# A change to a kernel

A Trainium2 kernel in raw Bass. Each change is traced through the code before it is run; then its result is given, and at the end why.

## The inputs

From the reference program:

~~~python
kernel_name = 'mk_cond_resid_d4_seqx_r8_238b59'
~~~

The reference program's inputs, by name, type and shape:

~~~text
x: float32 [8, 128, 512]
itok_B_0_7: int32 [8]
itok_B_2_6: int32 [8]
itok_B_0_15: int32 [8]
itok_Bx16_0_63: int32 [8, 16]
itok_B_207_1644: int32 [8]
L0_cond_W: float32 [512, 512]
L0_cond_Wr: float32 [8, 512]
L0_cond_A: float32 [8, 16, 512]
L0_cond_B: float32 [8, 512, 16]
L1_cond_W_gate: float32 [1376, 512]
L1_cond_W_up: float32 [1376, 512]
L1_cond_W_down: float32 [512, 1376]
L1_cond_A_gate: float32 [1, 16, 16, 512]
L1_cond_B_gate: float32 [1, 16, 1376, 16]
L1_cond_A_up: float32 [1, 16, 16, 512]
L1_cond_B_up: float32 [1, 16, 1376, 16]
L1_cond_A_down: float32 [1, 16, 16, 1376]
L1_cond_B_down: float32 [1, 16, 512, 16]
L2_cond_weight: float32 [16, 512, 512]
L3_cond_Wq: float32 [4096, 512]
L3_cond_Wk: float32 [1024, 512]
L3_cond_Wv: float32 [1024, 512]
L3_cond_Wo: float32 [512, 4096]
L3_cond_q_norm_w: float32 [128]
L3_cond_k_norm_w: float32 [128]
L3_cond_k_cache: float32 [64, 32, 8, 128]
L3_cond_v_cache: float32 [64, 32, 8, 128]
~~~

## The kernel

This version passes the check below. Parts that the changes do not touch are left out, as marked.

~~~python
import math
from contextlib import ExitStack
import concourse.bass as bass
from concourse import mybir
ALU = mybir.AluOpType
ACT = mybir.ActivationFunctionType
AX = mybir.AxisListType
F32 = mybir.dt.float32
F32R = mybir.dt.float32r
F16 = mybir.dt.float16
BF16 = mybir.dt.bfloat16
I32 = mybir.dt.int32
P = 128
NB, T, D = 8, 128, 512
NT = NB * T
HALF = NT // 2
KD = D // P
E, R = 8, 16
# ... lines 19 to 21 left out
HK, REP, DH = 8, 4, 128
PAGE, NPAGE = 32, 16
CACHED = PAGE * NPAGE
KEYS = CACHED + T
KT = KEYS // P
HB = 2
BLOCKS = HK // HB
STEPS = BLOCKS * NB
GROUPS = STEPS * HB
# ... lines 31 to 38 left out
def build(nc, a, out, x3_dram, turn_dram):
    ds = bass.ds
# ... lines 41 to 67 left out
    kc = [kv.take(f"kc{i}", [P, NPAGE, HB, PAGE]) for i in range(2)]
    vc = [kv.take(f"vc{i}", [P, CACHED // P, HB * DH]) for i in range(2)]
# ... lines 70 to 84 left out
    ident = small.take("ident", [P, P])
# ... lines 86 to 91 left out
    ids = small.take("ids", [1, 2 * NB + NB * NPAGE], I32)
# ... lines 93 to 106 left out
    prob = [ar.take(f"prob{i}", [P, REP, KEYS]) for i in range(2)]
# ... lines 108 to 122 left out
    vn_h, vn_l = ([ov.take(f"vn_{n}{i}", [P, HB, DH], F32R) for i in range(2)] for n in "hl")
    ov = Region(r_xb, 16 * KB)
    k_h, k_l = ([ov.take(f"k_{n}{i}", [P, NPAGE, PAGE], F32R) for i in range(2)] for n in "hl")
    v_h, v_l = ([ov.take(f"v_{n}{i}", [P, CACHED // P, DH], F32R) for i in range(2)] for n in "hl")
# ... lines 127 to 162 left out
    with ExitStack() as ctx:
        ps = ctx.enter_context(nc.psum_tensor("ps", [P, 8, 512], F32))
        s_ps = ps[:, 0:4, :].rearrange("p (s b) n -> p s (b n)", s=2)
        PT, OB, PJ = (4, 5), 6, 7
        def sem(name):
            return ctx.enter_context(nc.semaphore(name))
# ... lines 169 to 174 left out
        k_loaded, v_loaded = ([sem(f"{n}_loaded{i}") for i in range(2)] for n in "kv")
# ... lines 176 to 191 left out
        kc_high, kc_low, vc_high, vc_low = sem("kc_high"), sem("kc_low"), sem("vc_high"), sem("vc_low")
        vn_high, vn_low, q_low = sem("vn_high"), sem("vn_low"), sem("q_low")
        kv_projected, q_projected = sem("kv_projected"), sem("q_projected")
        squared, ms_ready, rstd_ready = sem("squared"), sem("ms_ready"), sem("rstd_ready")
        k_raw_ready, q_raw_ready, k_read, k_roped, q_sine, q_roped = sem("k_raw_ready"), sem("q_raw_ready"), sem("k_read"), sem("k_roped"), sem("q_sine"), sem("q_roped")
        q_cosine = sem("q_cosine")
        k_turned, k_taken, q_turned, q_taken = sem("k_turned"), sem("k_taken"), sem("q_turned"), sem("q_taken")
        scored, masked, exp_done, rden_ready, prob_ready = (
            sem("scored"), sem("masked"), sem("exp_done"), sem("rden_ready"), sem("prob_ready"))
        pt_full, pt_high, pt_low, pv_done = sem("pt_full"), sem("pt_high"), sem("pt_low"), sem("pv_done")
        o_taken, out_projected, out_added = sem("o_taken"), sem("out_projected"), sem("out_added")
        def wait(eng, s, v):
            if not (isinstance(v, int) and v <= 0):
                eng.wait_ge(s, v)
        def settle(eng, n):
            if not isinstance(n, int):
                eng.sem_inc(passed)
        def over_steps(eng, step):
            step(0, 0, False)
            step(1, 1, False)
            with eng.Fori(1, STEPS // 2 - 1) as c:
                step(2 * c, 0, False)
                step(2 * c + 1, 1, False)
            step(STEPS - 2, 0, False)
            step(STEPS - 1, 1, True)
        def over_hidden(eng, tile):
            tile(0, 0)
            tile(1, 1)
            with eng.Fori(1, FT // 2) as c:
# ... lines 221 to 223 left out
        def over_batches(eng, batch):
            batch(0, 0)
            batch(1, 1)
# ... lines 227 to 232 stand in the diff
            sp.dma_start(ids[:], a["ids"]).then_inc(rows_loaded, 16)
            sp.dma_start(xa[:], a["x"]).then_inc(x_loaded, 16)
            for dst, name in ((wr, "wr"), (a0, "a0"), (w0, "w0"), (b0, "b0")):
                sp.dma_start(dst[:], a[name]).then_inc(l0_loaded, 16)
            sp.wait_ge(rows_loaded, 16)
            for b in range(NB):
                row = sp.value_load(ids[0:1, b:b + 1], min_val=0, max_val=15)
                for name, dst in a_raw.items():
                    sp.dma_start(dst[:, b], a[name][ds(row, 1)].rearrange("o p k r -> (o p) k r")).then_inc(lora_loaded, 16)
                for dst, name in ((b_gate, "b_gate"), (b_up, "b_up"), (b_down, "b_down")):
                    sp.dma_start(dst[b * R:(b + 1) * R, :],
                                 a[name][ds(row, 1)].rearrange("o r f -> (o r) f")).then_inc(lora_loaded, 16)
            def load_gu(f, par):
                wait(sp, up_done, 2 * f - 2)
                sp.dma_start(w_gu[par][:], a["w_gu"][ds(f, 1)].rearrange("o p g k n -> (o p) g k n")
# ... lines 248 to 254 left out
            with sp.Fori(1, FT // 2) as c:
# ... lines 256 to 264 left out
            def load_w2(b, par):
                wait(sp, l2_out, b - 1)
                sp.wait_ge(rows_loaded, 16)
# ... lines 268 to 276 stand in the diff
            def load_step(m, par):
                wait(sp, q_projected, 2 * m - 2)
                settle(sp, m)
                wait(sp, q_roped, 2 * m - 2)
                settle(sp, m)
# ... lines 282 to 300 stand in the diff
                sp.wait_ge(w3_loaded, 48 * k)
                wait(sp, out_projected, 16 * (k - 1))
                load_w3(k)
                with sp.Fori(4 * (k - 1) + 1, 4 * k + 1 if k < BLOCKS - 1 else STEPS // 2) as c:
                    load_step(2 * c, 0)
                    load_step(2 * c + 1, 1)
            sp.wait_ge(out_added, GROUPS)
# ... lines 308 to 310 left out
        def _(pool):
# ... lines 312 to 323 left out
            pool.memset(ident[:], 0.0).then_inc(pool_step, 1)
            pool.wait_ge(pool_step, 1)
            pool.affine_select(out=ident[:], in_=ident[:], compare_op=ALU.not_equal, fill=1.0, base=0,
# ... lines 327 to 332 left out
            def b_slices(f, par):
                wait(pool, up_done, 2 * f - 2)
                pool.tensor_copy(b_now[par][:, 0], b_gate[:, ds(f * P, P)])
                pool.tensor_copy(b_now[par][:, 1], b_up[:, ds(f * P, P)]).then_inc(slice_ready, 1)
# ... lines 337 to 342 left out
            def rstd_k(m):
                pool.wait_ge(squared, 10 * m + 2)
                wait(pool, rstd_ready, 3 * m)
                settle(pool, m)
                pool.tensor_scalar(ms[:, 0:HB], ss_k[:], 1.0 / DH, EPS, ALU.mult, ALU.add).then_inc(ms_ready, 1)
                pool.wait_ge(ms_ready, 5 * m + 1)
                pool.tensor_tensor(rs_k[:], ms[:, 0:HB], neghalf[:, 0:HB], ALU.pow).then_inc(rstd_ready, 1)
            def rstd_q(m, s):
                pool.wait_ge(squared, 10 * m + 6 + 4 * s)
                pool.wait_ge(rstd_ready, 3 * m + 1 + s)
                if s == 0 or not isinstance(m, int) or m > 0:
                    wait(pool, masked, 8 * m + 4 * s - 4)
                settle(pool, m)
                pool.tensor_scalar(ms[:], ss_q[:, s], 1.0, DH * EPS, ALU.mult, ALU.add).then_inc(ms_ready, 1)
                pool.wait_ge(ms_ready, 5 * m + 2 + 2 * s)
                pool.tensor_tensor(ms[:], ms[:], neghalf[:], ALU.pow).then_inc(ms_ready, 1)
                pool.wait_ge(ms_ready, 5 * m + 3 + 2 * s)
                settle(pool, m)
                pool.tensor_scalar(rs_q[:, s], ms[:], -1.0, 1.0, ALU.mult, ALU.mult).then_inc(rstd_ready, 1)
            def sine_q(m, par, s):
                pool.wait_ge(q_raw_ready, 2 * m + s + 1)
                wait(pool, q_roped, 2 * m + s)
                settle(pool, m)
                pool.tensor_tensor(part_s[:], q_raw[:], turn[par][:, 1:2, :].to_broadcast([P, REP, DH]), ALU.mult
                                   ).then_inc(q_sine, 1)
            def scale_probs(j, s, h):
                pool.wait_ge(rden_ready, 4 * j + h + 1)
                settle(pool, j)
                pool.tensor_scalar(prob[s][:, h], prob[s][:, h], rden[:, s, h:h + 1], 1.0, ALU.mult, ALU.mult
                                   ).then_inc(prob_ready, 1)
            def low_k(m, par, s):
                pool.wait_ge(kc_high, 2 * m + s + 1)
                wait(pool, scored, 8 * m + 4 * s - 4)
                pool.tensor_tensor(k_l[s][:], kc[par][:, :, s, :], k_h[s][:].bitcast(F32), ALU.subtract).then_inc(kc_low, 1)
            def low_v(m, par, s):
                pool.wait_ge(vc_high, 2 * m + s + 1)
                wait(pool, pv_done, KT * (2 * m + s - 1))
                pool.tensor_tensor(v_l[s][:], vc[par][:, :, s * DH:(s + 1) * DH], v_h[s][:].bitcast(F32), ALU.subtract
                                   ).then_inc(vc_low, 1)
            low_k(0, 0, 0)
            low_k(0, 0, 1)
            low_v(0, 0, 0)
            rstd_k(0)
            sine_q(0, 0, 0)
# ... lines 387 to 414 stand in the diff
            pe.wait_ge(x_loaded, 16)
            pe.wait_ge(l0_loaded, 64)
            for b in range(NB):
                for k in range(KD):
                    mm = pe.matmul(ps[:, 6, b * E:(b + 1) * E], xa[:, k, b * T:(b + 1) * T], wr[:, k],
                                   start=k == 0, stop=k == KD - 1)
            mm.then_inc(logits_ready, 1)
            for hf in range(2):
                for k in range(KD):
                    mm = pe.matmul(ps[:, hf], a0[:, k], xa[:, k, hf * HALF:(hf + 1) * HALF],
                                   start=k == 0, stop=k == KD - 1)
                mm.then_inc(h0_ready, 1)
            pe.wait_ge(gates_ready, 1)
            pe.wait_ge(consts_ready, 1)
            for hf in range(2):
                for b in range(4 * hf, 4 * hf + 4):
                    mm = pe.transpose(ps[:, 2 + hf, b % 4 * T:(b % 4 + 1) * T], gate_x[:, b], ident[:])
                mm.then_inc(gate_t, 1)
# ... lines 433 to 444 left out
            for w, bank in ((a_gate, 4), (a_up, 6)):
                for hf in range(2):
                    for k in range(KD):
                        mm = pe.matmul(ps[:, bank + hf], w[:, k], xb[:, k, hf * HALF:(hf + 1) * HALF],
                                       start=k == 0, stop=k == KD - 1)
                    mm.then_inc(t_full, 1)
# ... lines 451 to 464 left out
            for hf in range(2):
                for f in range(FT):
                    mm = pe.matmul(ps[:, 4 + hf], a_down[:, f], act[:, f, hf * HALF:(hf + 1) * HALF],
                                   start=f == 0, stop=f == FT - 1)
                mm.then_inc(td_full, 1)
# ... lines 470 to 481 left out
            def adapter(b, par):
                pe.wait_ge(w2_loaded[par], 16 * (b // 2 + 1))
                wait(pe, x3_summed, b - 1)
                for o in range(KD):
                    for k in range(KD):
                        mm = pe.matmul(ps[:, 4 + par, o * T:(o + 1) * T], w2[par][:, k, o * P:(o + 1) * P],
                                       xa[:, k, ds(b * T, T)], start=k == 0, stop=k == KD - 1)
                mm.then_inc(l2_out, 1)
            def turn_x(b, par):
                pe.wait_ge(x3_summed, b + 1)
                wait(pe, acc_ready, b - 1)
                for k in range(KD):
                    mm = pe.transpose(ps[:, 6 + par, k * P:(k + 1) * P], x_sum[par][:, k], ident[:])
                mm.then_inc(x3_turned, 1)
# ... lines 496 to 498 left out
            over_batches(pe, layer2)
            pe.wait_ge(acc_ready, NB)
            def project_kv(m, par):
# ... lines 502 to 535 stand in the diff
                    mm = pe.transpose(ps[:, PJ, h * T:(h + 1) * T], q_rot[:, h], ident[:])
                mm.then_inc(q_turned, 1)
            def score(j, m, par, s, h):
                if h == 0:
                    pe.wait_ge(q_low, j + 1)
                    pe.wait_ge(kc_low, j + 1)
                wait(pe, exp_done, 4 * j + h - 1)
                slot = h % 2
                to = s_ps[:, slot, 0:CACHED]
                pe.matmul(to, q_h[s][:, h], k_h[s][:].rearrange("p j t -> p (j t)"), start=True, stop=False)
                pe.matmul(to, q_h[s][:, h], k_l[s][:].rearrange("p j t -> p (j t)"), start=False, stop=False)
                pe.matmul(to, q_l[s][:, h], k_h[s][:].rearrange("p j t -> p (j t)"), start=False, stop=True)
# ... lines 548 to 637 stand in the diff
                act_e.wait_ge(angle_ready, i + 1)
                act_e.activation(trig[:, i], red[:], ACT.Sin).then_inc(sin_ready, 1)
            act_e.wait_ge(tables_ready, 2)
# ... lines 641 to 654 left out
            def keep_x(b, par):
                act_e.wait_ge(x3_summed, b + 1)
                act_e.dma_start(x3_dram[ds(b, 1)].rearrange("o p k t -> (o p) k t"), x_sum[par][:]).then_inc(x3_stored[par], 16)
                act_e.wait_ge(x3_turned, b + 1)
                act_e.copy(acc[:, ds(b, 1), :].rearrange("p o n -> p (o n)"), ps[:, 6 + par]).then_inc(acc_ready, 1)
            over_batches(act_e, keep_x)
            def square(done, src, heads, dst):
                for h in range(heads):
                    wait(act_e, squared, done + h - 1)
# ... lines 664 to 670 stand in the diff
                act_e.wait_ge(k_raw_ready, m + 1)
                square(10 * m, k_raw, HB, ss_k[:])
            def take_raw_q(m, s):
                act_e.wait_ge(q_projected, 2 * m + s + 1)
                wait(act_e, q_roped, 2 * m + s)
                act_e.copy(q_raw[:], ps[:, PJ]).then_inc(q_raw_ready, 1)
            def square_q(m, s):
                act_e.wait_ge(q_raw_ready, 2 * m + s + 1)
                square(10 * m + 2 + 4 * s, q_raw, REP, ss_q[:, s])
            def take_k(m, par):
                act_e.wait_ge(k_turned, m + 1)
                wait(act_e, scored, 8 * m - 8)
                act_e.copy(k_new[par][:], ps[:, PJ, 0:HB * T]).then_inc(k_taken, 1)
            def take_q(m, s):
                act_e.wait_ge(q_turned, 2 * m + s + 1)
                wait(act_e, scored, 8 * m + 4 * s - 4)
                act_e.copy(q_h[s][:], ps[:, PJ])
                act_e.copy(q_t[s][:], ps[:, PJ]).then_inc(q_taken, 1)
            def exp_scores(j, s, h):
                act_e.wait_ge(masked, 4 * j + h + 1)
                if h == 0:
                    wait(act_e, pt_full, KT * (j - 1))
                act_e.activation(prob[s][:, h], s_ps[:, h % 2, 0:KEYS], ACT.Exp, bias=negmax[:, s, h:h + 1], scale=-1.0,
                                 accum_out=den[:, s, h:h + 1]).then_inc(exp_done, 1)
            def high_probs(i, s, t):
                act_e.wait_ge(pt_full, KT * i + t + 1)
                wait(act_e, pv_done, KT * i + t - 1)
                act_e.copy(pt_h[(s + t) % 2][:], ps[:, PT[(s + t) % 2]]).then_inc(pt_high, 1)
            def high_k(m, par, s):
                act_e.wait_ge(k_loaded[par], 16 * NPAGE * (m // 2 + 1))
                wait(act_e, scored, 8 * m + 4 * s - 4)
                act_e.copy(k_h[s][:], kc[par][:, :, s, :]).then_inc(kc_high, 1)
            def high_v(m, par, s):
                act_e.wait_ge(v_loaded[par], 16 * NPAGE * (m // 2 + 1))
                wait(act_e, pv_done, KT * (2 * m + s - 1))
# ... lines 706 to 763 stand in the diff
            count = [0]
            def link(ins):
# ... lines 766 to 802 left out
            for src, top, one in ((logit, top1, one1), (less, top2, one2)):
# ... lines 804 to 808 left out
                if one is one1:
# ... lines 810 to 827 left out
            for hf in range(2):
                for o in range(KD):
                    n = KD * hf + o
                    dve.wait_ge(l0_out, n + 1)
                    half = slice(hf * HALF, (hf + 1) * HALF)
                    dve.tensor_tensor(xb[:, o, half], xa[:, o, half], ps[:, 4 + n % 2], ALU.add).then_inc(x1_ready, 1)
            def own_rows(dst, bank, hf, done):
                dve.tensor_tensor(dst[:, hf * HALF:(hf + 1) * HALF].rearrange("p (b t) -> p b t", t=T),
                                  ps[:, bank].rearrange("p (b t) -> p b t", t=T),
                                  own[:, 4 * hf:4 * hf + 4].unsqueeze(2).to_broadcast([P, 4, T]), ALU.mult
# ... lines 838 to 842 left out
            def gated(f, par):
                for hf in range(2):
# ... lines 845 to 853 left out
                    dve.tensor_tensor(act[:, ds(f, 1), hf * HALF:(hf + 1) * HALF].rearrange("p o n -> p (o n)"),
# ... lines 855 to 859 left out
            for o in range(KD):
                for hf in range(2):
                    n = 2 * o + hf
                    dve.wait_ge(l1_out, n + 1)
                    half = slice(hf * HALF, (hf + 1) * HALF)
                    dve.tensor_tensor(xa[:, o, half], xb[:, o, half], ps[:, n % 4], ALU.add).then_inc(x2_ready, 1)
            dve.wait_ge(x2_ready, 2 * KD)
            def add_adapter(b, par):
# ... lines 868 to 870 left out
                dve.tensor_tensor(x_sum[par][:], xa[:, :, ds(b * T, T)],
                                  ps[:, 4 + par].rearrange("p (k t) -> p k t", t=T), ALU.add).then_inc(x3_summed, 1)
            over_batches(dve, add_adapter)
            def set_mask(m, par):
                dve.tensor_scalar(mask[par][:, 0:CACHED], iota[:], len_f[:, ds(m % NB, 1)], NEG, ALU.is_ge, ALU.mult
                                  ).then_inc(mask_ready, 1)
# ... lines 877 to 883 stand in the diff
                dve.wait_ge(q_taken, 2 * m + s + 1)
                wait(dve, scored, 8 * m + 4 * s - 4)
                dve.tensor_tensor(q_l[s][:], q_t[s][:], q_h[s][:].bitcast(F32), ALU.subtract).then_inc(q_low, 1)
            def rotate_k(m, par):
                dve.wait_ge(k_raw_ready, m + 1)
# ... lines 889 to 891 left out
                for h in range(HB):
                    for part, f in ((part_ck, 2), (part_sk, 3)):
                        last = dve.scalar_tensor_tensor(
                            out=part[:, h], in0=k_raw[:, h], scalar=rs_k[:, h:h + 1],
                            in1=turn[par][:, f], op0=ALU.mult, op1=ALU.mult)
                last.then_inc(k_read, 1)
# ... lines 898 to 909 stand in the diff
                dve.tensor_tensor(q_rot[:, :, 64:128], part_c[:, :, 64:128], part_s[:, :, 0:64], ALU.add).then_inc(q_roped, 1)
            def mask_scores(j, m, par, s, h):
                if h == 0:
                    dve.wait_ge(rstd_ready, 3 * m + 2 + s)
                if h == 0 and s == 0:
                    dve.wait_ge(mask_ready, m + 1)
                dve.wait_ge(scored, 4 * j + h + 1)
                settle(dve, j)
                x = s_ps[:, h % 2, 0:KEYS]
                dve.tensor_tensor_reduce(x, x, mask[par][:], rs_q[:, s, h:h + 1], 3.4e38, ALU.add, ALU.min,
                                         negmax[:, s, h:h + 1]).then_inc(masked, 1)
            def invert_sum(j, s, h):
                dve.wait_ge(exp_done, 4 * j + h + 1)
                dve.reciprocal(rden[:, s, h:h + 1], den[:, s, h:h + 1]).then_inc(rden_ready, 1)
            def low_probs(i, s, t):
                dve.wait_ge(pt_high, KT * i + t + 1)
                wait(dve, pv_done, KT * i + t - 1)
                x = (s + t) % 2
                dve.tensor_tensor(pt_l[x][:], ps[:, PT[x]], pt_h[x][:].bitcast(F32), ALU.subtract).then_inc(pt_low, 1)
            def take_o(i, s):
                dve.wait_ge(pv_done, KT * (i + 1))
                wait(dve, out_projected, i - 1)
                dve.tensor_copy(o_t[s][:], ps[:, OB]).then_inc(o_taken, 1)
            def add_out(i, b):
                dve.wait_ge(out_projected, i + 1)
                wait(dve, out_added, i)
                to = acc[:, ds(b, 1), :].rearrange("p o n -> p (o n)")
                dve.tensor_tensor(to, ps[:, PJ], to, ALU.add).then_inc(out_added, 1)
# ... lines 938 to 1003 stand in the diff
    import numpy as np
    import concourse.bacc as bacc
    from concourse.bass_utils import run_bass_kernel_spmd
    g = {n: np.asarray(v) for n, v in inputs.items()}
    def pieces(w):
        return w.T.reshape(KD, P, -1).transpose(1, 0, 2)
# ... lines 1010 to 1015 left out
    kvw = [np.stack([pieces(g[f"L3_cond_W{n}"][k * HB * DH:(k + 1) * HB * DH]) for k in range(BLOCKS)]) for n in "kv"]
    arrays = {
# ... lines 1018 to 1031 left out
        "wq": np.stack([pieces(w) for w in g["L3_cond_Wq"].reshape(BLOCKS, -1, D)]),
        "wkv": np.concatenate(kvw, axis=3),
        "wo": g["L3_cond_Wo"].reshape(D, BLOCKS, HB * REP, DH).transpose(1, 3, 2, 0),
        "k_cache": g["L3_cond_k_cache"].reshape(-1, PAGE, BLOCKS, HB, DH).transpose(0, 2, 4, 3, 1),
        "v_cache": g["L3_cond_v_cache"].reshape(-1, PAGE, BLOCKS, HB * DH).transpose(0, 2, 1, 3),
# ... lines 1037 to 1039 left out
        "ids": np.concatenate([g["itok_B_2_6"], g["itok_B_0_15"], g["itok_Bx16_0_63"].reshape(-1)])[None],
# ... lines 1041 to 1049 left out
    o = nc.dram_tensor("result", (NB, T, D), F32, kind="ExternalOutput").ap()
    x3 = nc.dram_tensor("x3_scratch", (NB, P, KD, T), F32, kind="Internal").ap()
# ... lines 1052 to 1055 left out
~~~

## The check

Each version is built for the chip and then run in the instruction-level simulator with its race detector on. The run must end, and the outputs must be finite and agree with the reference within bounds. A version can fail by a data race, a semaphore race, a deadlock, NaN or inf, wrong values, a read of memory that it has not written, or a refusal by the build. The simulator fills memory that was never written with NaN and refuses most reads of bytes that still belong to an earlier tile.

## Change 1, to the kernel above

~~~diff
--- before.py
+++ after.py
@@ -227,6 +227,10 @@
             with eng.Fori(1, NB // 2) as c:
                 batch(2 * c, 0)
                 batch(2 * c + 1, 1)
+        def more(n, ahead):
+            return not isinstance(n, int) or n + ahead < STEPS
+        def key_tile(t):
+            return (t - 1) % KT
         block = ctx.enter_context(nc.Block())
         @block.sync
         def _(sp):
@@ -268,9 +272,33 @@
                 row = sp.value_load(ids[0:1, ds(NB + b, 1)], min_val=0, max_val=15)
                 sp.dma_start(w2[par][:], a["w2"][ds(row, 1)].rearrange("o p k n -> (o p) k n")
                              ).then_inc(w2_loaded[par], 16)
+            def load_keys(m, par):
+                b, k = m % NB, m // NB
+                wait(sp, kc_low, 2 * m - 2)
+                settle(sp, m)
+                for j in range(NPAGE):
+                    page = sp.value_load(ids[0:1, ds(2 * NB + b * NPAGE + j, 1)], min_val=0, max_val=63)
+                    sp.dma_start(kc[par][:, j], a["k_cache"][ds(page, 1), ds(k, 1)].rearrange("g o d s t -> (g o d) s t")
+                                 ).then_inc(k_loaded[par], 16)
+            def load_values(m, par):
+                b, k = m % NB, m // NB
+                wait(sp, vc_low, 2 * m - 2)
+                settle(sp, m)
+                for j in range(NPAGE):
+                    page = sp.value_load(ids[0:1, ds(2 * NB + b * NPAGE + j, 1)], min_val=0, max_val=63)
+                    q = j % 4 * PAGE
+                    sp.dma_start(vc[par][q:q + PAGE, j // 4], a["v_cache"][ds(page, 1), ds(k, 1)].rearrange(
+                        "g o t n -> (g o t) n")).then_inc(v_loaded[par], 16)
             sp.wait_ge(up_done, 2 * FT)
-            over_batches(sp, load_w2)
+            load_w2(0, 0)
+            load_w2(1, 1)
             sp.wait_ge(l1_out, 2 * KD)
+            load_keys(0, 0)
+            with sp.Fori(1, NB // 2) as c:
+                load_w2(2 * c, 0)
+                load_w2(2 * c + 1, 1)
+            load_values(0, 0)
+            load_keys(1, 1)
             for i in range(2):
                 sp.wait_ge(x3_stored[i], 16 * NB // 2)
             sp.wait_ge(tables_stored, 64)
@@ -282,19 +310,10 @@
                 b, k = m % NB, m // NB
                 sp.dma_start(x_now[par][:], x3_dram[ds(b, 1)].rearrange("o p k t -> (o p) k t")).then_inc(step_loaded[par], 16)
                 sp.dma_start(turn[par][:], turn_dram[ds(b, 1)].rearrange("o p f d -> (o p) f d")).then_inc(step_loaded[par], 16)
-                wait(sp, kc_low, 2 * m - 2)
-                settle(sp, m)
-                for j in range(NPAGE):
-                    page = sp.value_load(ids[0:1, ds(2 * NB + b * NPAGE + j, 1)], min_val=0, max_val=63)
-                    sp.dma_start(kc[par][:, j], a["k_cache"][ds(page, 1), ds(k, 1)].rearrange("g o d s t -> (g o d) s t")
-                                 ).then_inc(k_loaded[par], 16)
-                wait(sp, vc_low, 2 * m - 2)
-                settle(sp, m)
-                for j in range(NPAGE):
-                    page = sp.value_load(ids[0:1, ds(2 * NB + b * NPAGE + j, 1)], min_val=0, max_val=63)
-                    q = j % 4 * PAGE
-                    sp.dma_start(vc[par][q:q + PAGE, j // 4], a["v_cache"][ds(page, 1), ds(k, 1)].rearrange(
-                        "g o t n -> (g o t) n")).then_inc(v_loaded[par], 16)
+                if not (isinstance(m, int) and m < 2):
+                    load_keys(m, par)
+                if not (isinstance(m, int) and m < 1):
+                    load_values(m, par)
             load_step(0, 0)
             load_step(1, 1)
             for k in range(1, BLOCKS):
@@ -387,28 +406,27 @@
             rstd_q(0, 0)
             sine_q(0, 0, 1)
             rstd_q(0, 1)
-            for h in range(REP):
+            for h in range(REP - 1):
                 scale_probs(0, 0, h)
+            def half(j, s, v, k):
+                scale_probs(j - 1, 1 - s, REP - 1)
+                if v is None:
+                    return
+                if k and s == 1:
+                    rstd_k(k[0])
+                scale_probs(j, s, 0)
+                low_v(*v)
+                if k:
+                    low_k(*k)
+                    sine_q(*k)
+                scale_probs(j, s, 1)
+                if k:
+                    rstd_q(k[0], k[2])
+                scale_probs(j, s, 2)
             def step(n, par, last):
                 m, j = n + 1, 2 * n + 1
-                low_v(n, par, 1)
-                if not last:
-                    low_k(m, 1 - par, 0)
-                    rstd_k(m)
-                scale_probs(j, 1, 0)
-                if not last:
-                    sine_q(m, 1 - par, 0)
-                    rstd_q(m, 0)
-                for h in range(1, REP):
-                    scale_probs(j, 1, h)
-                if not last:
-                    low_v(m, 1 - par, 0)
-                    low_k(m, 1 - par, 1)
-                    sine_q(m, 1 - par, 1)
-                    scale_probs(j + 1, 0, 0)
-                    rstd_q(m, 1)
-                    for h in range(1, REP):
-                        scale_probs(j + 1, 0, h)
+                half(j, 1, (n, par, 1), (m, 1 - par, 0) if not last else None)
+                half(j + 1, 0, (m, 1 - par, 0) if not last else None, (m, 1 - par, 1) if not last else None)
             over_steps(pool, step)
         @block.tensor
         def _(pe):
@@ -502,34 +520,35 @@
                 blk = m // NB
                 pe.wait_ge(w3_loaded, 48 * (blk + 1))
                 pe.wait_ge(step_loaded[par], 32 * (m // 2 + 1))
-                wait(pe, out_added, 2 * m - 2)
                 wait(pe, q_taken, 2 * m)
                 for k in range(KD):
                     mm = pe.matmul(ps[:, PJ], x_now[par][:, k], w_block("wkv", blk)[:, k, :], start=k == 0, stop=k == KD - 1)
                 mm.then_inc(kv_projected, 1)
             def w_block(name, blk):
                 return w3_set(name, ds(blk % 2, 1) if not isinstance(blk, int) else blk % 2)
-            def project_q(m, par, s):
-                if s == 0:
-                    pe.wait_ge(k_raw_ready, m + 1)
-                    pe.wait_ge(vn_low, m + 1)
-                else:
-                    wait(pe, out_added, 2 * m - 1)
-                    pe.wait_ge(q_taken, 2 * m + 1)
-                for k in range(KD):
+            def project_q(m, par, s, k0, k1):
+                if k0 == 0:
+                    if s == 0 and isinstance(m, int) and m < 2:
+                        pe.wait_ge(k_raw_ready, m + 1)
+                        pe.wait_ge(vn_low, m + 1)
+                    wait(pe, out_added, 2 * m - 2 + s)
+                    if m_is_first(m) and s == 1:
+                        pe.wait_ge(k_taken, 1)
+                for k in range(k0, k1):
                     mm = pe.matmul(ps[:, PJ], x_now[par][:, k],
                                    w_block("wq", m // NB)[:, k, s * REP * DH:(s + 1) * REP * DH],
                                    start=k == 0, stop=k == KD - 1)
-                mm.then_inc(q_projected, 1)
+                if k1 == KD:
+                    mm.then_inc(q_projected, 1)
+            def m_is_first(m):
+                return isinstance(m, int) and m == 0
             def turn_k(m):
-                pe.wait_ge(q_raw_ready, 2 * m + 1)
+                pe.wait_ge(q_taken, 2 * m + 1)
                 pe.wait_ge(k_roped, m + 1)
                 for s in range(HB):
                     mm = pe.transpose(ps[:, PJ, s * T:(s + 1) * T], k_rot[:, s], ident[:])
                 mm.then_inc(k_turned, 1)
             def turn_q(m, s):
-                if s == 0:
-                    pe.wait_ge(k_taken, m + 1)
                 pe.wait_ge(q_raw_ready, 2 * m + s + 1)
                 pe.wait_ge(q_roped, 2 * m + s + 1)
                 for h in range(REP):
@@ -548,90 +567,91 @@
                 pe.matmul(s_ps[:, slot, CACHED:KEYS], q_t[s][:, h], k_new[par][:, s], start=True, stop=True
                           ).then_inc(scored, 1)
             def turn_probs(i, s, t):
-                if t == 0:
-                    pe.wait_ge(prob_ready, 4 * i + 4)
                 wait(pe, pt_low, KT * i + t - 1)
+                c = key_tile(t) * P
                 for h in range(REP):
-                    mm = pe.transpose(ps[:, PT[(s + t) % 2], h * T:(h + 1) * T], prob[s][:, h, t * P:(t + 1) * P], ident[:])
+                    if t == 0:
+                        pe.wait_ge(prob_ready, 4 * i + h + 1)
+                    mm = pe.transpose(ps[:, PT[(s + t) % 2], h * T:(h + 1) * T], prob[s][:, h, c:c + P], ident[:])
                 mm.then_inc(pt_full, 1)
-            def weigh(i, par, s, t):
+            def weigh(i, m, par, s, t):
                 if t == 0:
                     wait(pe, o_taken, i)
-                    pe.wait_ge(vc_low, i + 1)
-                vh, vl = (v_h[s][:, t], v_l[s][:, t]) if t < KT - 1 else (vn_h[par][:, s], vn_l[par][:, s])
+                    pe.wait_ge(vn_low, m + 1)
+                    vh, vl = vn_h[par][:, s], vn_l[par][:, s]
+                else:
+                    if t == 1:
+                        pe.wait_ge(vc_low, i + 1)
+                    vh, vl = v_h[s][:, key_tile(t)], v_l[s][:, key_tile(t)]
                 x = (s + t) % 2
                 pe.wait_ge(pt_high, KT * i + t + 1)
                 pe.matmul(ps[:, OB], vh, pt_h[x][:], start=t == 0, stop=False)
                 pe.matmul(ps[:, OB], vl, pt_h[x][:], start=False, stop=False)
                 pe.wait_ge(pt_low, KT * i + t + 1)
                 pe.matmul(ps[:, OB], vh, pt_l[x][:], start=False, stop=t == KT - 1).then_inc(pv_done, 1)
-            def project_out(i, blk, s, before, value):
+            def project_out(i, blk, s, *before):
                 pe.wait_ge(o_taken, i + 1)
-                pe.wait_ge(before, value)
+                for semaphore, value in before:
+                    pe.wait_ge(semaphore, value)
                 for h in range(REP):
                     mm = pe.matmul(ps[:, PJ], o_t[s][:, h], w_block("wo", blk)[:, s * REP + h, :],
                                    start=h == 0, stop=h == REP - 1)
                 mm.then_inc(out_projected, 1)
             project_kv(0, 0)
-            project_q(0, 0, 0)
+            project_q(0, 0, 0, 0, KD)
+            turn_q(0, 0)
             turn_k(0)
-            turn_q(0, 0)
-            project_q(0, 0, 1)
+            project_q(0, 0, 1, 0, KD)
             turn_q(0, 1)
+            project_kv(1, 1)
             for h in range(REP):
                 score(0, 0, 0, 0, h)
+            def half(i, n, par, s, scores, queries, out_rows):
+                if scores:
+                    score(*scores, 0)
+                if out_rows:
+                    project_out(*out_rows)
+                turn_probs(i, s, 0)
+                turn_probs(i, s, 1)
+                if queries:
+                    project_q(*queries, 0, 2)
+                weigh(i, n, par, s, 0)
+                turn_probs(i, s, 2)
+                if queries:
+                    project_q(*queries, 2, KD)
+                if scores:
+                    score(*scores, 1)
+                weigh(i, n, par, s, 1)
+                turn_probs(i, s, 3)
+                if scores:
+                    score(*scores, 2)
+                if queries:
+                    turn_q(queries[0], s)
+                weigh(i, n, par, s, 2)
+                turn_probs(i, s, 4)
+                weigh(i, n, par, s, 3)
+                if queries and s == 0:
+                    turn_k(queries[0])
+                if scores:
+                    score(*scores, 3)
+                weigh(i, n, par, s, 4)
             def step(n, par, last):
-                i, j, m = 2 * n, 2 * n + 1, n + 1
-                score(j, n, par, 1, 0)
-                if not (isinstance(n, int) and n == 0):
-                    project_out(i - 1, (n - 1) // NB, 1, q_taken, 2 * n + 2)
-                turn_probs(i, 0, 0)
-                turn_probs(i, 0, 1)
-                if not last:
-                    project_kv(m, 1 - par)
-                weigh(i, par, 0, 0)
-                score(j, n, par, 1, 1)
-                turn_probs(i, 0, 2)
-                if not last:
-                    project_q(m, 1 - par, 0)
-                weigh(i, par, 0, 1)
-                turn_probs(i, 0, 3)
-                score(j, n, par, 1, 2)
-                weigh(i, par, 0, 2)
-                turn_probs(i, 0, 4)
-                if not last:
-                    turn_k(m)
-                weigh(i, par, 0, 3)
-                if not last:
-                    turn_q(m, 0)
-                score(j, n, par, 1, 3)
-                weigh(i, par, 0, 4)
-                if not last:
-                    score(j + 1, m, 1 - par, 0, 0)
-                    project_out(i, n // NB, 0, q_taken, 2 * n + 3)
+                i, m = 2 * n, n + 1
+                first = isinstance(n, int) and n == 0
+                if more(n, 1):
+                    kv_read = ((k_raw_ready, n + 2), (vn_low, n + 2))
+                    k_read_out = ((k_taken, n + 2),)
                 else:
-                    project_out(i, n // NB, 0, out_added, 2 * n)
-                turn_probs(i + 1, 1, 0)
-                turn_probs(i + 1, 1, 1)
-                if not last:
-                    project_q(m, 1 - par, 1)
-                weigh(i + 1, par, 1, 0)
-                if not last:
-                    score(j + 1, m, 1 - par, 0, 1)
-                turn_probs(i + 1, 1, 2)
-                weigh(i + 1, par, 1, 1)
-                turn_probs(i + 1, 1, 3)
-                if not last:
-                    score(j + 1, m, 1 - par, 0, 2)
-                weigh(i + 1, par, 1, 2)
-                turn_probs(i + 1, 1, 4)
-                weigh(i + 1, par, 1, 3)
-                if not last:
-                    turn_q(m, 1)
-                    score(j + 1, m, 1 - par, 0, 3)
-                weigh(i + 1, par, 1, 4)
+                    kv_read = ((q_taken, 2 * n + 2),)
+                    k_read_out = ((out_added, 2 * n),)
+                half(i, n, par, 0, (i + 1, n, par, 1), (m, 1 - par, 0) if not last else None,
+                     (i - 1, (n - 1) // NB, 1) + kv_read if not first else None)
+                half(i + 1, n, par, 1, (i + 2, m, 1 - par, 0) if not last else None,
+                     (m, 1 - par, 1) if not last else None, (i, n // NB, 0) + k_read_out)
+                if more(n, 2):
+                    project_kv(n + 2, par)
             over_steps(pe, step)
-            project_out(GROUPS - 1, BLOCKS - 1, 1, out_added, GROUPS - 1)
+            project_out(GROUPS - 1, BLOCKS - 1, 1, (out_added, GROUPS - 1))
         @block.scalar
         def _(act_e):
             for i in range(2):
@@ -664,7 +684,7 @@
                     act_e.activation(junk[:, h % 2], src[:, h], ACT.Square, accum_out=dst[:, h:h + 1]).then_inc(squared, 1)
             def take_kv(m, par):
                 act_e.wait_ge(kv_projected, m + 1)
-                wait(act_e, pv_done, 2 * KT * (m - 1))
+                wait(act_e, pv_done, KT * (2 * m - 3) + 1)
                 act_e.copy(vn_h[par][:], ps[:, PJ, HB * DH:2 * HB * DH]).then_inc(vn_high, 1)
                 wait(act_e, k_read, m)
                 act_e.copy(k_raw[:], ps[:, PJ, 0:HB * DH]).then_inc(k_raw_ready, 1)
@@ -706,58 +726,48 @@
                 act_e.copy(v_h[s][:], vc[par][:, :, s * DH:(s + 1) * DH]).then_inc(vc_high, 1)
             high_k(0, 0, 0)
             high_k(0, 0, 1)
-            high_v(0, 0, 0)
             take_kv(0, 0)
             take_raw_q(0, 0)
             square_q(0, 0)
+            take_q(0, 0)
             take_k(0, 0)
-            take_q(0, 0)
             take_raw_q(0, 1)
             square_q(0, 1)
             take_q(0, 1)
+            high_v(0, 0, 0)
+            take_kv(1, 1)
             for h in range(REP):
                 exp_scores(0, 0, h)
+            def half(i, s, v, k):
+                if v:
+                    exp_scores(i + 1, 1 - s, 0)
+                    high_v(*v)
+                if k:
+                    high_k(*k)
+                high_probs(i, s, 0)
+                high_probs(i, s, 1)
+                high_probs(i, s, 2)
+                if k:
+                    take_raw_q(k[0], s)
+                    square_q(k[0], s)
+                if v:
+                    exp_scores(i + 1, 1 - s, 1)
+                high_probs(i, s, 3)
+                if k:
+                    take_q(k[0], s)
+                high_probs(i, s, 4)
+                if v:
+                    exp_scores(i + 1, 1 - s, 2)
+                if k and s == 0:
+                    take_k(k[0], k[1])
+                if v:
+                    exp_scores(i + 1, 1 - s, 3)
             def step(n, par, last):
-                i, j, m = 2 * n, 2 * n + 1, n + 1
-                exp_scores(j, 1, 0)
-                high_probs(i, 0, 0)
-                high_probs(i, 0, 1)
-                high_v(n, par, 1)
-                if not last:
-                    high_k(m, 1 - par, 0)
-                    take_kv(m, 1 - par)
-                exp_scores(j, 1, 1)
-                high_probs(i, 0, 2)
-                if not last:
-                    take_raw_q(m, 0)
-                high_probs(i, 0, 3)
-                if not last:
-                    square_q(m, 0)
-                exp_scores(j, 1, 2)
-                high_probs(i, 0, 4)
-                if not last:
-                    take_k(m, 1 - par)
-                    take_q(m, 0)
-                exp_scores(j, 1, 3)
-                if not last:
-                    exp_scores(j + 1, 0, 0)
-                high_probs(i + 1, 1, 0)
-                high_probs(i + 1, 1, 1)
-                if not last:
-                    high_v(m, 1 - par, 0)
-                    high_k(m, 1 - par, 1)
-                    take_raw_q(m, 1)
-                    exp_scores(j + 1, 0, 1)
-                high_probs(i + 1, 1, 2)
-                if not last:
-                    square_q(m, 1)
-                high_probs(i + 1, 1, 3)
-                if not last:
-                    exp_scores(j + 1, 0, 2)
-                high_probs(i + 1, 1, 4)
-                if not last:
-                    take_q(m, 1)
-                    exp_scores(j + 1, 0, 3)
+                m = n + 1
+                half(2 * n, 0, (n, par, 1), (m, 1 - par, 0) if not last else None)
+                half(2 * n + 1, 1, (m, 1 - par, 0) if not last else None, (m, 1 - par, 1) if not last else None)
+                if more(n, 2):
+                    take_kv(n + 2, par)
             over_steps(act_e, step)
         @block.vector
         def _(dve):
@@ -877,7 +887,7 @@
             def low_vn(m, par):
                 dve.wait_ge(vn_high, m + 1)
                 dve.wait_ge(k_raw_ready, m + 1)
-                wait(dve, pv_done, 2 * KT * (m - 1))
+                wait(dve, pv_done, KT * (2 * m - 3) + 1)
                 dve.tensor_tensor(vn_l[par][:].rearrange("p s d -> p (s d)"), ps[:, PJ, HB * DH:2 * HB * DH],
                                   vn_h[par][:].rearrange("p s d -> p (s d)").bitcast(F32), ALU.subtract).then_inc(vn_low, 1)
             def low_q(m, s):
@@ -898,12 +908,13 @@
                 dve.wait_ge(k_read, m + 1)
                 dve.tensor_tensor(k_rot[:, :, 0:64], part_ck[:, :, 0:64], part_sk[:, :, 64:128], ALU.add)
                 dve.tensor_tensor(k_rot[:, :, 64:128], part_ck[:, :, 64:128], part_sk[:, :, 0:64], ALU.add).then_inc(k_roped, 1)
-            def rotate_q(m, par, s):
+            def cosine_q(m, par, s):
                 dve.wait_ge(q_raw_ready, 2 * m + s + 1)
                 wait(dve, q_roped, 2 * m + s)
-                wait(dve, q_turned, 2 * m + s)
                 dve.tensor_tensor(part_c[:], q_raw[:], turn[par][:, 0:1, :].to_broadcast([P, REP, DH]), ALU.mult
                                   ).then_inc(q_cosine, 1)
+            def sum_q(m, s):
+                wait(dve, q_turned, 2 * m + s)
                 dve.wait_ge(q_cosine, 2 * m + s + 1)
                 dve.wait_ge(q_sine, 2 * m + s + 1)
                 dve.tensor_tensor(q_rot[:, :, 0:64], part_c[:, :, 0:64], part_s[:, :, 64:128], ALU.add)
@@ -938,66 +949,58 @@
             dve.wait_ge(acc_ready, NB)
             set_mask(0, 0)
             low_vn(0, 0)
+            cosine_q(0, 0, 0)
+            sum_q(0, 0)
             rotate_k(0, 0)
-            rotate_q(0, 0, 0)
             low_q(0, 0)
-            rotate_q(0, 0, 1)
+            cosine_q(0, 0, 1)
+            sum_q(0, 1)
             low_q(0, 1)
-            mask_scores(0, 0, 0, 0, 0)
-            for h in range(1, REP):
+            for h in range(REP):
                 mask_scores(0, 0, 0, 0, h)
-                invert_sum(0, 0, h - 1)
-            invert_sum(0, 0, REP - 1)
+                if h > 0:
+                    invert_sum(0, 0, h - 1)
+            def half(i, s, scores, queries, out_rows):
+                if queries and s == 0:
+                    low_vn(queries[0], queries[1])
+                if scores:
+                    mask_scores(*scores, 0)
+                invert_sum(i, s, REP - 1)
+                if scores:
+                    invert_sum(i + 1, 1 - s, 0)
+                if out_rows:
+                    add_out(*out_rows)
+                low_probs(i, s, 0)
+                low_probs(i, s, 1)
+                if queries and s == 0:
+                    set_mask(queries[0], queries[1])
+                    rotate_k(queries[0], queries[1])
+                low_probs(i, s, 2)
+                if queries:
+                    cosine_q(*queries)
+                if scores:
+                    mask_scores(*scores, 1)
+                if queries:
+                    sum_q(queries[0], s)
+                if scores:
+                    invert_sum(i + 1, 1 - s, 1)
+                low_probs(i, s, 3)
+                if scores:
+                    mask_scores(*scores, 2)
+                if queries:
+                    low_q(queries[0], s)
+                low_probs(i, s, 4)
+                if scores:
+                    invert_sum(i + 1, 1 - s, 2)
+                    mask_scores(*scores, 3)
+                take_o(i, s)
             def step(n, par, last):
-                i, j, m = 2 * n, 2 * n + 1, n + 1
-                mask_scores(j, n, par, 1, 0)
-                if not (isinstance(n, int) and n == 0):
-                    add_out(i - 1, (n - 1) % NB)
-                low_probs(i, 0, 0)
-                low_probs(i, 0, 1)
-                if not last:
-                    low_vn(m, 1 - par)
-                    set_mask(m, 1 - par)
-                mask_scores(j, n, par, 1, 1)
-                invert_sum(j, 1, 0)
-                low_probs(i, 0, 2)
-                if not last:
-                    rotate_k(m, 1 - par)
-                low_probs(i, 0, 3)
-                mask_scores(j, n, par, 1, 2)
-                invert_sum(j, 1, 1)
-                if not last:
-                    rotate_q(m, 1 - par, 0)
-                low_probs(i, 0, 4)
-                if not last:
-                    low_q(m, 0)
-                mask_scores(j, n, par, 1, 3)
-                invert_sum(j, 1, 2)
-                take_o(i, 0)
-                if not last:
-                    mask_scores(j + 1, m, 1 - par, 0, 0)
-                invert_sum(j, 1, 3)
-                add_out(i, n % NB)
-                low_probs(i + 1, 1, 0)
-                low_probs(i + 1, 1, 1)
-                if not last:
-                    mask_scores(j + 1, m, 1 - par, 0, 1)
-                    invert_sum(j + 1, 0, 0)
-                low_probs(i + 1, 1, 2)
-                if not last:
-                    rotate_q(m, 1 - par, 1)
-                low_probs(i + 1, 1, 3)
-                if not last:
-                    mask_scores(j + 1, m, 1 - par, 0, 2)
-                    invert_sum(j + 1, 0, 1)
-                low_probs(i + 1, 1, 4)
-                if not last:
-                    low_q(m, 1)
-                    mask_scores(j + 1, m, 1 - par, 0, 3)
-                    invert_sum(j + 1, 0, 2)
-                take_o(i + 1, 1)
-                if not last:
-                    invert_sum(j + 1, 0, 3)
+                i, m = 2 * n, n + 1
+                first = isinstance(n, int) and n == 0
+                half(i, 0, (i + 1, n, par, 1), (m, 1 - par, 0) if not last else None,
+                     (i - 1, (n - 1) % NB) if not first else None)
+                half(i + 1, 1, (i + 2, m, 1 - par, 0) if not last else None,
+                     (m, 1 - par, 1) if not last else None, (i, n % NB))
             over_steps(dve, step)
             add_out(GROUPS - 1, NB - 1)
 def kernel(**inputs):
~~~

### Trace

1. The diff, hunk by hunk:
 - Helpers `more` and `key_tile`.
 - SP: `load_keys` and `load_values` are split out of `load_step`; keys 0, values 0 and keys 1 move ahead of the `x3_stored` waits (kc, vc, k_loaded, v_loaded).
 - Pool: steps are recast as `half`, and the last probability scale of a group slips into the next half.
 - PE: `project_kv` runs one step earlier, `project_q` is split into k ranges, `turn_q` comes before `turn_k`, key tiles are rotated so the new keys come first, `project_out` takes several waits (banks 0 to 7, PJ = 7).
 - ACT: `take_q` now precedes `take_k`; the `take_kv` wait on pv_done changes; `half` is used.
 - DVE: the `low_vn` wait changes, `rotate_q` is split into `cosine_q` and `sum_q`, and order changes.

2. SP. `load_keys(0,0)` has `wait(sp, kc_low, -2)` skipped and m=1 gives 0, skipped. `load_step` skips keys for m<2 and values for m<1, so each k_loaded and v_loaded count is reached once. Whether kc or vc share bytes with earlier buffers cannot be told, since the `kv` region lines are left out. For m=n+2, `load_step` needs q_projected 2n+2 and vc_low 2n+2; the latter comes from `low_v(n, par, 1)` in step n, while `project_kv(n + 2, par)` needs, of the loads in `load_step`, only those counted on step_loaded, issued ahead of the key and value loads. For w3 at k=2, out_projected 16 comes in step 8's first half, before `project_kv(10)` ends that step. No cycle.

3. Bank PJ, n=1, m=2. `project_kv(2)` ended step 0 after q_taken 4. `project_out(1)` waits k_raw_ready 3 and vn_low 3, the last readers of those columns. `project_q(2,0)` waits out_added 2; `turn_q` waits q_raw_ready 5; `turn_k` waits q_taken 5; `project_out(2)` waits k_taken 3; `project_q(2,1)` waits out_added 3; `project_kv(3)` waits q_taken 6. In step 0, where no first `project_out` runs, `project_q(1,0)` itself waits k_raw_ready 2 and vn_low 2. In the last step the waits are q_taken 2n+2, then out_added 2n, then GROUPS-1. PJ is ordered. Splitting the accumulation at k=2 is harmless: only banks 4, 5 and OB are written in between, and the Trainium skill's PSUM page confines a first matmul's clearing of bits to its own bank.

4. Rotated tiles. `key_tile(0)` = 4, then 0,1,2,3. `weigh` at t=0 uses vn with `vn_low, m + 1`; t=1 waits vc_low i+1. vn[par] of m-2 is last read by group 2m-3 at t=0, whose pv_done count is KT*(2m-3)+1. `take_kv` and `low_vn` wait exactly that: m=2 gives 6, m=1 is negative and skipped, matching an unused slot. Closed.

5. Pool counts. ms_ready rises 1+2+2=5 per m in the order rstd_k, rstd_q(0), rstd_q(1). Squares run 10m..10m+9 in ACT order: `take_kv(1)` comes after all of m=0, then `square_q(1,0)`, `square_q(1,1)`, then `take_kv(2)`. `ss_k` is overwritten only after k_read m, which follows the rotation that uses `rs_k`. `scale_probs(j - 1, 1 - s, 3)` needs rden_ready 4j, which DVE's `invert_sum(i, s, REP - 1)` supplies early in its half. Closed. Reuse of `prob[s]` is guarded by pt_full KT*(j-1), as before, and that also orders den and rden.

6. DVE. `sum_q` waits q_turned 2m+s before writing q_rot, and q_cosine and q_sine before reading. `cosine_q` waits q_roped 2m+s, so the earlier `sum_q` has finished with part_c. Closed.

7. Who orders `k_new` now? The writer is ACT: `act_e.copy(k_new[par][:], ...).then_inc(k_taken, 1)`. The reader is PE in `score`: `pe.matmul(s_ps[:, slot, CACHED:KEYS], q_t[s][:, h], k_new[par][:, s], ...)`. `score` waits only on q_low, kc_low and exp_done; it has no k_taken wait. Before the change ACT ran `take_k` then `take_q`, so q_taken 2m+1 (hence q_low 2m+1) came after the k_new copy. The change reverses this, so q_low no longer covers it.

8. Trip one. Group 0 is covered: `project_q(0, 0, 1, 0, KD)` contains `pe.wait_ge(k_taken, 1)` before `score(0, 0, 0, 0, h)`. Next is step 0, half 1: `scores` = (2, 1, 1, 0), so its first line is score(2,1,1,0,0), reading k_new[1]. Its waits are:
 - q_low 3, from `low_q(1,0)`, which needs q_taken 3; ACT's `take_q(1,0)` is issued before `high_probs(0, 0, 4)`, and `take_k(1,1)` comes two instructions later still.
 - kc_low 3, from `low_k(1,1,0)`, which needs kc_high 3, early in ACT's half 0.
 - exp_done 4*2+0-1 = 7.
 ACT's half 0 emits exp_scores(1,1,0), (1), (2) as exp_done 5, 6, 7, then `take_k(k[0], k[1])`, then exp_scores(1,1,3) as 8. A count of 7 is reached just before `take_k`.

9. Could an earlier PE wait cover it? Before this point PE runs `turn_k(1)` (waits q_taken 3 and k_roped 2), score(1,...,3) (exp_done 6) and `weigh(0,...,4)` (pt_high 5 and pt_low 5, from before `take_k`). None follows the copy. The first k_taken wait for this m is in `project_out(*out_rows)` through `k_read_out = ((k_taken, n + 2),)`, and in `half` it stands after `score(*scores, 0)`. So the fourth matmul of that score and the copy into k_new[1] are unordered.

10. A middle trip, n=10, m=11: score(22, h=0) waits exp_done 87. ACT's exp for group 21, h=2, gives 4*21+3 = 87, again one instruction ahead of `take_k(11, 1)`. The gap is in every step with a following m. Three matmuls precede the k_new read, so the copy may often finish in time, but the Trainium skill states that the engines synchronise only through semaphores, so this delay orders nothing.

11. Is the opposite direction guarded? `wait(act_e, scored, 8 * m - 8)` keeps the copy behind the old reads of k_new[par] from step m-2, so only the new read is exposed.

12. Weighing. No deadlock cycle or illegal operand emerged; the alias of kc and vc with early buffers stays open because its lines are left out. The k_new read in score(2m, h=0) lacks an ordering on every schedule, first at step 0's second half, and a race detector should report it there. Values might otherwise come out right. The forecast is a data race on k_new between ACT and PE.

Verdict before the run: it fails with a data race (chance of passing: 6 in 100).

### Result

The version deadlocked.

~~~text
DeadlockException: Deadlock detected!
simulate(): machine quiescent with 22 timeline(s) still parked — deadlock:
  core 0 I-1420: parked on SemWait { wait: SyncWait { sync_type: semaphore, id: 166, ant_name: Some("q_projected"), wait_mode: sem_ge_reg, wait_value: None, wait_reg: Some("SP_tmp_1417") }, receive_overhead_ns: 0 }
  core 0 I-5337: parked on SemWait { wait: SyncWait { sync_type: semaphore, id: 160, ant_name: Some("vc_high"), wait_mode: sem_ge_imm, wait_value: Some(1), wait_reg: None }, receive_overhead_ns: 35 }
  core 0 I-6421: parked on SemWait { wait: SyncWait { sync_type: semaphore, id: 175, ant_name: Some("q_roped"), wait_mode: sem_ge_imm, wait_value: Some(1), wait_reg: None }, receive_overhead_ns: 29 }
[cut]
~~~

## Trying a fix

The cut message shows SP on q_projected, I-5337 on vc_high at 1 and I-6421 on q_roped at 1. These fit Pool's low_v(0, 0, 0) and PE's turn_q(0, 0). ACT now runs high_v(0, 0, 0) after its take_q calls; take_q(0, 0) needs q_turned 1, hence turn_q, q_roped 1 and sum_q(0, 0), which needs q_sine 1. Pool's sine_q(0, 0, 0) stands behind low_v, still waiting for high_v: a cycle set off by the ACT move. Moving low_v behind rstd_q(0, 1) matches ACT's new order and keeps the change. Separately, steps 7 to 10 of the trace found k_new unordered, since take_k now follows take_q; score must wait for k_taken m + 1 at h == 0.

~~~diff
--- before.py
+++ after.py
@@ -401,5 +401,4 @@
             low_k(0, 0, 0)
             low_k(0, 0, 1)
-            low_v(0, 0, 0)
             rstd_k(0)
             sine_q(0, 0, 0)
@@ -407,4 +406,5 @@
             sine_q(0, 0, 1)
             rstd_q(0, 1)
+            low_v(0, 0, 0)
             for h in range(REP - 1):
                 scale_probs(0, 0, h)
@@ -559,4 +559,5 @@
                     pe.wait_ge(q_low, j + 1)
                     pe.wait_ge(kc_low, j + 1)
+                    pe.wait_ge(k_taken, m + 1)
                 wait(pe, exp_done, 4 * j + h - 1)
                 slot = h % 2
~~~

Pool can now supply both sine products and scales before waiting for vc_high 1, and ACT reaches high_v before its first exponentials. The k_taken wait adds no cycle: turn_k stands earlier on PE, and take_k(m) needs no score of group 2m. The walked step has no other blocked wait. The remaining risk is the early key and value loads, which may share bytes with buffers on left-out lines, or an unseen wait in rotate_k. Chance of passing: 80 in 100.

The patched version passed the check.

The run confirms that the prologue no longer deadlocks and that the patched version passes; it was not run on a chip. The patch cures both faults, but no run tested the `k_taken` hunk alone. "score must wait for k_taken m + 1 at h == 0" is too wide: only `s == 0` needs it, since for `s == 1` that count is already met. Given up: Pool's earlier place for `low_v(0, 0, 0)`, and the freedom of three matmuls that read no `k_new` to run before `take_k`.

## Why change 1 failed

The deciding rule is that each engine's stream stops at an unmet wait, so an increment that stands behind the wait cannot release it. The Trainium skill's architecture page gives each engine its own stream, synchronised only by semaphores, so a chip would hang as well (not run). Before the change, ACT's `high_v(0, 0, 0)` stood before `take_kv(0, 0)` and waited only for `v_loaded`, so Pool's early `low_v` was safe.

The second fault follows the same page: a read is ordered after another engine's write only through a count raised after that write. Before the change `take_k` preceded `take_q` on ACT, so `q_low` covered the copy into `k_new`.

The trace in hindsight. Step 5's counts hold, but they do not show that the order can be run. It added up `ms_ready` and `squared`, wrote "Closed", and never walked Pool's prologue, whose `low_v(0, 0, 0)` line stands unchanged in the printed kernel, just above the diff's Pool hunk. Step 6 likewise closed `sum_q` without following its `q_sine` wait to Pool. Step 2's "No cycle" covered only SP's own waits, yet step 12 widened it to "No deadlock cycle or illegal operand emerged". Step 1 did not mention the move of `high_v`. Listing the printed calls before the first `half` on Pool, ACT, PE and DVE side by side would have shown the ring.

Steps 7 to 10 stand on recount. This second fault is real in the code but lies beyond the prologue, so the failing run never reached it, and no run shows a race report for it.

To carry over. When a change moves a producer later in one engine's stream, in the prologue or in a step, write all engines' calls of that stretch side by side and follow each wait to its increment, including consumers on engines whose lines did not move. Where the move puts a write behind an increment that used to cover it, its reader on another engine needs a wait on a count raised after the write. Semaphore totals that agree do not show that the order can be run.
